# A change to a kernel

A Trainium2 kernel in raw Bass. Each change is traced through the code before it is run; then its result is given, and at the end why.

## The inputs

The reference program's inputs, by name, type and shape:

~~~text
x: float32 [4, 512, 512]
fside_BxSx1_0: float32 [4, 512, 1]
cond_2048: float32 [4, 512]
L1_cond_ada_w: float32 [512, 3072]
L1_cond_ada_b: float32 [3072]
L1_cond_qkv_w: float32 [512, 6144]
L1_cond_qkv_b: float32 [6144]
L1_cond_out_w: float32 [2048, 512]
L1_cond_out_b: float32 [512]
L1_cond_ffn_w1: float32 [512, 2048]
L1_cond_ffn_b1: float32 [2048]
L1_cond_ffn_w2: float32 [2048, 512]
L1_cond_ffn_b2: float32 [512]
~~~

## The kernel

This version passes the check below. Parts that the changes do not touch are left out, as marked.

~~~python
from contextlib import ExitStack
import numpy as np
import concourse.bass as bass
from concourse import mybir
F32 = mybir.dt.float32
F32R = mybir.dt.float32r
I32 = mybir.dt.int32
U16 = mybir.dt.uint16
BF16 = mybir.dt.bfloat16
F16 = mybir.dt.float16
ALU = mybir.AluOpType
ACT = mybir.ActivationFunctionType
AX = mybir.AxisListType
P = 128
B, T, D = 4, 512, 512
H, DH = 16, 128
F = 2048
KTOP = 5120
EPS = 1e-6
SCALE = DH ** -0.5
C = D // P
NT = T // P
KC = F // P
HALF = 1024
QUAD = 4
# ... lines 26 to 28 left out
STEPS = 32
LEVEL = 16
NCOUNT = T * T // P // 2
EXACT = "counts up to 2048 are exact in float16"
FIRST_TOTAL = 5
HEAD_STEPS = H - FIRST_TOTAL
# ... lines 35 to 40 stand in the diff
TOP_BIT = float(1 << (LEVEL - 1))
BIG = float(1 << (LEVEL + 1))
FIRST_V, FIRST_S = 992, 1056
SHORT = P * FIRST_S // 2 - KTOP + 0.5
# ... lines 45 to 60 left out
BACK_LAST = 7
# ... lines 62 to 89 left out
def rows_half(n):
    at = n - unit_half(8, 0)
    return (at // 2, at % 2) if at >= 0 else None
PLACE = places()
PLACES = [(region, half) for region in range(2) for half in range(2)]
def turns():
    turn, uses = {}, dict.fromkeys(PLACES, 0)
    for n in range(NHALF):
        turn[n] = uses[PLACE[n]]
# ... lines 99 to 102 left out
EARLY = 4
# ... lines 104 to 106 left out
DESKS = 3
# ... lines 108 to 110 left out
def mlp_place(n):
    return ("mlp_in", n // 4, n % 4) if n < KC else ("mlp_out", 0, n - KC)
def is_t0(t):
    return isinstance(t, int) and t == 0
def count_split(t):
# ... lines 116 to 121 stand in the diff
    ctx = ExitStack()
    with ctx:
        here = [(nc.sbuf_base + 31) // 32 * 32]
        def at(name, shape, dt, offset):
            return nc.alloc_sbuf_tensor_at(name, shape, dt, offset=offset)
# ... lines 127 to 144 left out
        qk = new("qk", [P, 2, 2, T], F32R)
        act_at = room(2 * KC * T * 4)
# ... lines 147 to 149 left out
        prob = at("prob", [P, NT, T], F32, prob_at)
        xr = at("xr", [P, NT, D], F32, prob_at)
        pt_at = room(2 * NT * T * 4)
        probT = at("probT", [P, 2, NT, T], F32R, pt_at)
        low = at("low", [P, NT * T], F32, pt_at)
        eqm = at("eqm", [P, NT * T], BF16, pt_at + NT * T * 4)
        signs = at("signs", [P, NT * T], BF16, pt_at + NT * T * 6)
        v_at = room(2 * 2 * NT * T * 4)
        v = at("v", [P, 2, 2, NT, QUAD * DH], F32R, v_at)
        yT = at("yT", [P, C, T], F32, v_at)
        gate_row = at("gate_row", [P, 2, D], F32, v_at)
# ... lines 161 to 166 stand in the diff
        passed_at = room(2 * FIRST_S)
        passed_s = at("passed_s", [P, FIRST_S], BF16, passed_at)
        gate_t = at("gate_t", [B * 2 * C, P], F32, passed_at)
        small = new("small", [P, NCOLS], F32)
        ident = new("ident", [P, P], F32)
        ones = new("ones", [P, P], F16)
        minus_half = new("minus_half", [P, P], F16)
        before = new("before", [P, P], F16)
# ... lines 175 to 178 left out
        rowmax = new("rowmax", [P, NT], F32)
        nbias = new("nbias", [P, NT], F32)
        nxmax = new("nxmax", [P, NT], F32)
        nxsum = new("nxsum", [P, NT], F32)
        rowsum = new("rowsum", [P, NT], F32)
        rinv = new("rinv", [P, NT], F32)
# ... lines 185 to 198 left out
        sign_sum = new("sign_sum", [P, 1], F16)
        far_cand = new("far_cand", [P, 1], F32)
        n_eq = new("n_eq", [P, 1], F16)
        need = new("need", [P, 1], F32)
        table = new("table", [P, 1], F32)
        eps = bounds[:, 3:4]
        factor = new("factor", [P, NT], F32)
# ... lines 206 to 211 stand in the diff
        bank = [ctx.enter_context(nc.psum_tensor(f"bank{i}", [P, 512], F32)) for i in range(8)]
        def total(step):
            return bank[6 if step < HEAD_STEPS else 3]
        def sem(name):
            return ctx.enter_context(nc.semaphore(name))
        small_in, ada_in, xn_in, tb_in = sem("small_in"), sem("ada_in"), sem("xn_in"), sem("tb_in")
        xr_in = sem("xr_in")
        raw_in = [sem("raw_in0"), sem("raw_in1")]
        ident_zero, consts_ready = sem("ident_zero"), sem("consts_ready")
        w_hi, w_ready = sem("w_hi"), sem("w_ready")
        w_saved = {place: sem(f"w_saved{place[0]}{place[1]}") for place in PLACES}
        w_in = {place: sem(f"w_in{place[0]}{place[1]}") for place in PLACES}
        ada_done = sem("ada_done")
        q_done, k_done, v_done, pv_done = sem("q_done"), sem("k_done"), sem("v_done"), sem("pv_done")
        q_hi, k_hi, v_hi, o_hi = sem("q_hi"), sem("k_hi"), sem("v_hi"), sem("o_hi")
        q_lo, k_lo, v_lo, o_lo = sem("q_lo"), sem("k_lo"), sem("v_lo"), sem("o_lo")
# ... lines 228 to 233 stand in the diff
        xt_lo0, xm_first = sem("xt_lo0"), sem("xm_first")
        f_done, g_done, h_hi, h_lo = sem("f_done"), sem("g_done"), sem("h_hi"), sem("h_lo")
        gates_turned, gates_copied = sem("gates_turned"), sem("gates_copied")
        y2_half, y2_tile, gated_ready, rows_saved, row_in = (sem("y2_half"), sem("y2_tile"), sem("gated_ready"),
                                                             sem("rows_saved"), sem("row_in"))
        xmax_ready, xexp_done, adj_ready, diag_done = (sem("xmax_ready"), sem("xexp_done"),
                                                       sem("adj_ready"), sem("diag_done"))
        cand_ready, counted_v, counted_s, total_ready = (sem("cand_ready"), sem("counted_v"),
                                                         sem("counted_s"), sem("total_ready"))
        ties_counted, ranks_ready, xm_ready = sem("ties_counted"), sem("ranks_ready"), sem("xm_ready")
        low_scaled = sem("low_scaled")
        signs_summed, far_ready = sem("signs_summed"), sem("far_ready")
        ada_raw, ada_ready = sem("ada_raw"), sem("ada_ready")
        x0_in = [sem(f"x0_in{i}") for i in range(NT)]
        y_added, y2_added = sem("y_added"), sem("y2_added")
# ... lines 249 to 256 left out
        def wait_apart(eng, signal, value):
            eng.wait_ge(signal, value)
            eng.sem_inc(waits_met, 1)
        desk_saved = [sem(f"desk_saved{i}") for i in range(DESKS)]
        def desk(k):
            turn = (k - EARLY) % DESKS
            if turn == 2:
                return qk[:, :, :, :].rearrange("p a s t -> p (a s t)").rearrange("p (s n) -> p s n", s=2)
            at = turn * 2 * HALF
# ... lines 266 to 280 left out
        def _(sp):
# ... lines 282 to 288 left out
            def load_raw(lo, hi, saves=True):
                for k in range(lo, hi):
# ... lines 291 to 295 left out
                    else:
                        at = (by[0] % 2 * 4 + 2 * by[1]) * P
# ... lines 298 to 305 left out
            def load_split(b, n, freed, count):
                wait_apart(sp, freed, count)
                sp.dma_start(w_place(n), scratch[n]).then_inc(w_in[PLACE[n]], 16)
# ... lines 309 to 314 left out
            def load_qk(b, h):
                if h >= 2:
                    load_split(b, qk_half(h), k_done, b * H + (h - 1))
                else:
                    load_split(b, qk_half(h), y2_tile, b * OUT_TILES)
            def load_unit_half(b, u, half):
                n = unit_half(u, half)
                if u == 0:
                    load_split(b, n, v_done, b * H + H)
# ... lines 324 to 330 stand in the diff
                    load_split(b, n, f_done, b * KC + 4 * (u - 5))
                else:
                    load_split(b, n, y2_half, b * OUT_HALVES + (2 * (u - 10) + half + 1))
            def load_unit(b, u):
                for half in range(2):
                    load_unit_half(b, u, half)
            def load_x(b):
                sp.dma_start(rank, seq(x_seq, b)).then_inc(xn_in, 16)
                row = cond[b:b + 1, :] if isinstance(b, int) else cond[bass.ds(b, 1), :]
                sp.dma_start(tb[:, :], row.to_broadcast([P, T])).then_inc(tb_in, 16)
            def load_x_again(b):
                sp.dma_start(xr[:, :, :].rearrange("p i d -> p (i d)"), seq(x_seq, b)).then_inc(xr_in, 16)
            def store(b):
                wait_apart(sp, y2_added, (b + 1) * OUT_TILES)
                sp.dma_start(seq(out_seq, b), x2[:, :, :].rearrange("p i d -> p (i d)"))\
                    .then_inc(out_stored, 16)
            def store_tile(t):
                wait_apart(sp, y2_added, (B - 1) * OUT_TILES + t + 1)
                sp.dma_start(out[B - 1].rearrange("(p i) d -> p i d", p=P)[:, t, :], x2[:, t, :])\
                    .then_inc(out_stored, 16)
            def save_gate_rows():
                wait_apart(sp, gates_copied, 1)
                sp.dma_start(gate_rows, gate_t[:, :]).then_inc(rows_saved, 16)
            def load_gate_row(b):
                wait_apart(sp, y_added, b + 1)
# ... lines 356 to 361 stand in the diff
                    save_split(k)
                wait_apart(sp, xm_ready, 1)
                load_x(1)
                save_gate_rows()
                for i in range(DESKS):
                    sp.wait_ge(desk_saved[i], 16 * len(range(i, len(PRE), DESKS)))
# ... lines 368 to 371 left out
                wait_apart(sp, pt_done, H * NT)
# ... lines 373 to 382 left out
                sp.wait_ge(rows_saved, 16)
# ... lines 384 to 387 left out
                for place in PLACES:
                    sp.wait_ge(w_saved[place], 16 * w_credit(place))
            def sequence(b, last=False):
                load_v(b, 0)
                load_qk(b, 0)
                load_qk(b, 1)
                store(b - 1)
                if not last:
# ... lines 396 to 411 stand in the diff
                load_unit_half(b, 3, 1)
                for u in range(4, 9):
                    load_unit(b, u)
# ... lines 415 to 417 left out
            sp.sem_inc(out_stored, STORE_CREDIT)
            for place in PLACES:
                sp.sem_inc(w_in[place], 16 * w_credit(place))
            for i in range(NT):
                sp.dma_start(rank[:, i * T:(i + 1) * T], x_seq[0][:, i * T:(i + 1) * T]).then_inc(x0_in[i], 16)
            sp.wait_ge(x0_in[NT - 1], 16)
# ... lines 424 to 435 left out
        def _(pool):
# ... lines 437 to 451 left out
            def clear_diagonal(t, *tiles):
                for i in tiles:
                    wait_apart(pool, adj_ready, t * NT + i + 1)
                    nc.gpsimd.affine_select(out=adj[:, i, :], in_=adj[:, i, :], compare_op=ALU.not_equal,
                                            fill=minus_inf, base=-i, pattern=[[1, T]],
                                            channel_multiplier=-NT).then_inc(diag_done, 1)
# ... lines 458 to 478 left out
            def split_on_desk(k):
                if k == HOLD:
                    wait_apart(pool, cand_ready, LEVEL + 1)
                turn = (k - EARLY) // DESKS
# ... lines 483 to 489 left out
            def finish_modulation():
# ... lines 491 to 499 left out
                pool.drain()
# ... lines 501 to 506 left out
            def first_sequence():
                for k in range(AHEAD, NHALF):
                    if ORDER[k] == qk_half(4):
                        clear_diagonal(1, 0, 1)
                    if ORDER[k] == qk_half(5):
                        clear_diagonal(1, 2, 3)
# ... lines 513 to 518 stand in the diff
            for k in range(EARLY):
                split_early(k)
            for k in range(EARLY, AHEAD):
                split_on_desk(k)
# ... lines 523 to 530 stand in the diff
            def topk_exp(t):
                for i in range(NT):
                    act_e.wait_ge(xmax_ready, t * NT + (i + 1))
                    nc.scalar.activation(adj[:, i, :], adj[:, i, :], ACT.Exp, bias=nxmax[:, i:i + 1],
                                         accum_out=nxsum[:, i:i + 1]).then_inc(xexp_done, 1)
            def topk_count(t, step):
                at = count_split(t)
                src = keys16[:, at:, 1] if step < LEVEL else low[:, at:]
                if t == 1 and step == 0:
                    act_e.wait_ge(rows_saved, 16)
                act_e.wait_ge(cand_ready, t * (STEPS + 1) + (step + 1))
                with nc.allow_low_precision(reason=EXACT):
                    nc.scalar.activation(passed_s[:, :2 * NCOUNT - at], src, ACT.Sign, bias=cand[:, :], scale=-1.0,
                                         accum_out=cnt_s[:, :]).then_inc(counted_s, 1)
            def topk_sides(t):
                act_e.wait_ge(cand_ready, t * (STEPS + 1) + STEPS + 1)
                with nc.allow_low_precision(reason=EXACT):
                    nc.scalar.activation(signs[:, :], low[:, :], ACT.Sign, bias=cand[:, :], scale=-1.0,
                                         accum_out=sign_sum[:, :]).then_inc(signs_summed, 1)
# ... lines 550 to 558 left out
            def ln_hi(k, shift, scale1, rows=slice(0, T), root_at=None):
                for c in range(C):
# ... lines 561 to 563 left out
                    nc.scalar.activation(xT[:, 0, c, rows], bank[c][:, rows], ACT.Identity,
                                         bias=shift[:, c:c + 1], scale=scale1[:, c:c + 1]).then_inc(xt_hi, 1)
# ... lines 566 to 589 left out
            def split_unit(b, u, *halves_of_it):
                for half in halves_of_it or (0, 1):
# ... lines 592 to 598 left out
                    elif u < 10:
                        split_hi(b, n, f_done, b * KC + 4 * (u - 5))
                    else:
                        split_hi(b, n, y2_half, b * OUT_HALVES + (2 * (u - 10) + half + 1))
            def v_part(b, idx):
                act_e.wait_ge(v_done, b * H + (idx + 1))
                if b and idx == 0:
# ... lines 606 to 613 stand in the diff
                                     bias=col("bq", h))\
                    .then_inc(q_hi, 1)
                act_e.wait_ge(k_done, b * H + (h + 1))
                nc.scalar.activation(qk[:, 1, 0, :], bank[5 if h else 2][:, :], ACT.Identity,
                                     bias=col("bk", h))\
                    .then_inc(k_hi, 1)
            def head(b, h, last):
                for i in range(NT):
                    if h == 0 and i == 1:
                        split_v(b, 1, 1)
                    act_e.wait_ge(nbias_ready, b * (H * NT) + (h * NT + i + 1))
                    nc.scalar.activation(prob[:, i, :], bank[i][:, :], ACT.Exp, bias=nbias[:, i:i + 1],
                                         scale=SCALE, accum_out=rowsum[:, i:i + 1]).then_inc(exp_done, 1)
                if h + 1 < H:
                    qk_part(b, h + 1)
                if h + 2 < H:
                    split_qk(b, h + 2)
                else:
                    split_unit(b, 1, h - (H - 2))
                for j in range(NT):
                    act_e.wait_ge(pt_done, b * (H * NT) + (h * NT + j + 1))
                    nc.scalar.copy(probT[:, 0, j, :], bank[j][:, :]).then_inc(pt_hi, 1)
                if FIRST_TOTAL <= h + 1 and not last:
                    topk_count(b + 1, h + 1 - FIRST_TOTAL)
                if h + QUAD < H:
                    v_part(b, h + QUAD)
                if h == 0 and not last:
                    topk_exp(b + 1)
                refill(b, h, 0)
                act_e.wait_ge(pv_done, b * H + (h + 1))
# ... lines 644 to 649 stand in the diff
                elif h == 11:
                    split_unit(b, 0, half)
            def sequence(b, last=False):
                split_qk(b, 0)
                split_qk(b, 1)
                for idx in range(3):
                    v_part(b, idx)
                qk_part(b, 0)
                nc.scalar.activation(table[:, :], ident[:, 0:1], ACT.Exp)
# ... lines 659 to 665 stand in the diff
                        if step + 1 < STEPS:
                            topk_count(b + 1, step + 1)
                        else:
                            topk_sides(b + 1)
# ... lines 670 to 675 stand in the diff
                        split_unit(b, 3, r // 2)
                    next_count(("out", 2, r))
                split_unit(b, 4)
                ln_root(b * LNS + 2, 0, NT // 2)
# ... lines 680 to 683 left out
                for n in range(KC + GELU_LAG):
# ... lines 685 to 688 left out
                    act_e.wait_ge(f_done, b * KC + (f + 1))
                    if f >= 4:
                        act_e.wait_ge(h_lo, b * KC + (f - 3))
                    bk = bank[BANKS["mlp_in"][f]]
                    nc.scalar.activation(tmp[:, f % 4, :], bk[:, :], ACT.Gelu,
                                         bias=col("b1", f)).then_inc(g_done, 1)
                    nc.scalar.activation(act[:, 0, f, :], bk[:, :], ACT.Gelu,
                                         bias=col("b1", f)).then_inc(h_hi, 1)
# ... lines 697 to 744 left out
        def _(dve):
            V = nc.vector
# ... lines 747 to 849 left out
            def take_moments(lo, hi, parts):
                dve.drain()
                for i in range(lo, hi):
                    ins = V.bn_aggr(meanvar[:, i, :], stats[:, i, 0:parts, :].rearrange("p a s -> p (a s)"))
# ... lines 854 to 858 left out
            def scale_rows(k, src, lo, hi):
# ... lines 860 to 863 left out
                dve.drain()
                V.scalar_tensor_tensor(newt[:, lo:hi], newt[:, lo:hi], -0.5, var[:, lo:hi], ALU.mult, ALU.mult)
                dve.drain()
                V.scalar_tensor_tensor(rstd[:, lo:hi], newt[:, lo:hi], 1.5, rstd[:, lo:hi], ALU.add, ALU.mult)
                dve.drain()
                for i in range(lo, hi):
                    V.tensor_scalar(z[:, i, :], src[:, i, :], meanvar[:, i, 0:1], rstd[:, i:i + 1],
                                    ALU.subtract, ALU.mult).then_inc(z_ready, 1)
            def modulate_lo(k, rows=slice(0, T), done=xt_lo):
                for c in range(C):
                    dve.wait_ge(xt_full, k * C + (c + 1))
                    dve.wait_ge(xt_hi, k * C + (c + 1))
                    V.tensor_tensor(xT[:, 1, c, rows], tmp[:, c, rows], xT[:, 0, c, rows].bitcast(F32),
                                    ALU.subtract).then_inc(done, 1)
# ... lines 878 to 885 stand in the diff
                dve.wait_ge(q_hi, b * H + (h + 1))
                biased_lo(qk[:, 0, 1, :], bank[4 if h else 1][:, :], col("bq", h), qk[:, 0, 0, :]).then_inc(q_lo, 1)
                dve.wait_ge(k_hi, b * H + (h + 1))
                biased_lo(qk[:, 1, 1, :], bank[5 if h else 2][:, :], col("bk", h), qk[:, 1, 0, :]).then_inc(k_lo, 1)
            def topk_under_head(t, h):
                if h == 0:
                    topk_rowmax(t)
                elif h == 1:
                    topk_adj(t, 0, 2)
                elif h == 2:
                    topk_adj(t, 2, NT)
                    topk_keys(t, 0, 1)
                elif h == 3:
                    topk_keys(t, 1, 3)
                elif h == 4:
                    topk_keys(t, 3, NT)
                    start_level(t, 0)
                elif h >= FIRST_TOTAL:
                    count(t, h + 1 - FIRST_TOTAL)
            def head(b, h, last):
                tile = h * NT
                for i in range(NT + 1):
                    if i < NT:
                        dve.wait_ge(scores, b * (H * NT) + (tile + i + 1))
                        V.reduce_max(rowmax[:, i:i + 1], bank[i][:, :], AX.X)
                    if i:
                        dve.wait_ge(exp_done, b * (H * NT) + (tile + i))
                        V.reciprocal(rinv[:, i - 1:i], rowsum[:, i - 1:i])
                    dve.drain()
                    if i < NT:
                        V.tensor_scalar(nbias[:, i:i + 1], rowmax[:, i:i + 1], -SCALE, None, ALU.mult)\
                            .then_inc(nbias_ready, 1)
                    if i:
                        V.tensor_scalar(prob[:, i - 1, :], prob[:, i - 1, :], rinv[:, i - 1:i], None, ALU.mult)\
                            .then_inc(prob_ready, 1)
                if FIRST_TOTAL <= h and not last:
                    topk_move(b + 1, h - FIRST_TOTAL)
                if h + 1 < H:
                    qk_part(b, h + 1)
                for j in range(NT):
                    dve.wait_ge(pt_hi, b * (H * NT) + (tile + j + 1))
                    V.tensor_tensor(probT[:, 1, j, :], bank[j][:, :], probT[:, 0, j, :].bitcast(F32),
                                    ALU.subtract).then_inc(pt_lo, 1)
                if not last:
                    topk_under_head(b + 1, h)
                if h + QUAD < H:
# ... lines 932 to 937 stand in the diff
            def hidden_lo(b, f):
                dve.wait_ge(h_hi, b * KC + (f + 1))
                V.tensor_tensor(act[:, 1, f, :], tmp[:, f % 4, :], act[:, 0, f, :].bitcast(F32),
                                ALU.subtract).then_inc(h_lo, 1)
            def sequence(b, last=False):
                src = ada[:, 2 * C:6 * C, b] if isinstance(b, int) else \
                    ada[:, 2 * C:6 * C, bass.ds(b, 1)].rearrange("p c a -> p (c a)")
                V.tensor_copy(ada2[:, :], src)
                for idx in range(3):
                    v_part(b, idx)
# ... lines 948 to 954 stand in the diff
                def attn_gate(u, half=0):
                    dve.wait_ge(y_done, b * Y_PIECES + (u + 1 + half))
                    gate(y_gated, u, "ob", ada2[:, 0:C], bank[BANKS["out"][u + half]],
                         ROWS[half] if u == C - 1 else slice(0, T))
                def mlp_finish(t):
                    bk = bank[BANKS["mlp_out"][t]]
                    dve.wait_ge(y2_tile, b * OUT_TILES + (t + 1))
                    V.tensor_tensor(bk[:, :], bk[:, :], gate_row[:, 0, :], ALU.mult)
                    dve.drain()
                    V.tensor_tensor(x2[:, t, :], x2[:, t, :], bk[:, :], ALU.add).then_inc(y2_added, 1)
                def add_gated_bias():
# ... lines 966 to 968 left out
                    dve.drain()
                def add_back(u, base, bk, lo=0, hi=NT):
                    part = slice(u * P, (u + 1) * P)
                    return V.tensor_tensor(x2[:, lo:hi, part], base[:, lo:hi, part],
                                           bank[bk][:, 0:(hi - lo) * P].rearrange("p (i j) -> p i j", i=hi - lo),
                                           ALU.add)
                def attn_add(u, half=0):
                    dve.wait_ge(y_back, b * Y_PIECES + (u + 1 + half))
                    if u < C - 1:
# ... lines 978 to 985 stand in the diff
                    if r in (1, 2):
                        attn_add(r - 1)
                attn_gate(2)
                attn_gate(3, 0)
                attn_add(2)
                attn_add(3, 0)
                dve.drain()
# ... lines 993 to 996 left out
                dve.drain()
# ... lines 998 to 1051 left out
        def _(pe):
            def mm3(dst, w_hi_ap, w_lo_ap, x_hi_ap, x_lo_ap, first, last):
                pe.matmul(dst, w_hi_ap, x_hi_ap, start=first, stop=False)
                pe.matmul(dst, w_hi_ap, x_lo_ap, start=False, stop=False)
                return pe.matmul(dst, w_lo_ap, x_hi_ap, start=False, stop=last)
            def take_total(t, step):
                if is_t0(t) and step:
                    pe.wait_ge(cand_ready, step + 1)
                weight_v, weight_s = (big, minus_half_big) if is_t0(t) else (ones, minus_half)
                if is_t0(t):
                    pe.matmul(total(step)[:, 0:1], big[:, :], offset[:, :], start=True, stop=False)
                pe.wait_ge(counted_v, t * STEPS + (step + 1))
                pe.wait_ge(counted_s, t * STEPS + (step + 1))
                pe.matmul(total(step)[:, 0:1], weight_v[:, :], cnt_v[:, :], start=not is_t0(t), stop=False)
                pe.matmul(total(step)[:, 0:1], weight_s[:, :], cnt_s[:, :], start=False, stop=True)\
                    .then_inc(total_ready, 1)
# ... lines 1068 to 1126 left out
            def v_tile(b, idx):
                q, m = idx // 4, idx % 4
                if idx >= QUAD:
                    pe.wait_ge(v_lo, b * H + idx)
                for c in range(C):
                    if m == 0 and c % 2 == 0:
                        w_wait(pe, b, v_half(q, c // 2))
                    ins = v_mm(bank[7], m, c)
                ins.then_inc(v_done, 1)
            def qk_proj(b, h):
                w_wait(pe, b, qk_half(h))
                for which, done in ((0, q_done), (1, k_done)):
                    bk = bank[(4 if h else 1) + which]
                    if h == 1:
                        pe.wait_ge(v_lo, b * H + (which + 1))
                    for c in range(C):
                        part = slice((h % 2) * HALF + c * 2 * P + which * P, (h % 2) * HALF + c * 2 * P + which * P + P)
                        ins = mm3(bk[:, :], w[:, 1, 0, part], w[:, 1, 1, part], xT[:, 0, c, :], xT[:, 1, c, :],
                                  c == 0, c == C - 1)
                    ins.then_inc(done, 1)
            def head(b, h, last):
                pe.wait_ge(q_lo, b * H + (h + 1))
                pe.wait_ge(k_lo, b * H + (h + 1))
                for i in range(NT):
                    rows = slice(i * P, (i + 1) * P)
# ... lines 1152 to 1163 left out
                for j in range(NT):
                    for i in range(NT):
                        ins = pe.transpose(bank[j][:, i * P:(i + 1) * P], prob[:, i, j * P:(j + 1) * P], ident[:, :])
# ... lines 1167 to 1174 left out
                if m == 0:
                    pe.wait_ge(v_lo, b * H + 4 * (q + 1))
                pe.wait_ge(o_lo, b * H + (h + 1))
                if 0 <= step < HEAD_STEPS and not last:
                    pe.wait_ge(cand_ready, (b + 1) * (STEPS + 1) + (step + 2))
                for j in range(NT):
                    pe.wait_ge(pt_lo, b * (H * NT) + (h * NT + j + 1))
                    part = slice(m * P, (m + 1) * P)
# ... lines 1183 to 1188 stand in the diff
                    bk, at = (BACK_LAST, i - NT // 2) if half else (u, i)
                    ins = pe.transpose(bank[bk][:, at * P:(at + 1) * P], yT[:, u, i * P:(i + 1) * P], ident[:, :])
                ins.then_inc(back, 1)
            def wide(b, phase, u, lo, hi, done, rows=slice(0, T), half=0):
# ... lines 1193 to 1199 stand in the diff
                              act[:, 0, kc, rows], act[:, 1, kc, rows], kc == 0, kc == KC - 1)
                    if kc == KC - 1:
                        ins.then_inc(done, 1)
            def mlp_out(b, last):
                def out_mm(t, kc):
                    region, half = PLACE[unit_half(8 + kc // 4, kc % 4 // 2)]
                    rows = slice(t * P, (t + 1) * P)
                    parts = w[:, region, :, half * HALF:(half + 1) * HALF].rearrange("p a (u k n) -> p a u k n", u=C, k=2)
                    return mm3(bank[BANKS["mlp_out"][t]][:, :], act[:, 0, kc, rows], act[:, 1, kc, rows],
                               parts[:, 0, :, kc % 2, :], parts[:, 1, :, kc % 2, :], kc == 0, kc == KC - 1)
                for kc in range(0, KC - 4, 2):
                    w_wait(pe, b, unit_half(8 + kc // 4, kc % 4 // 2))
                    pe.wait_ge(h_lo, b * KC + (kc + 2))
                    for t in range(OUT_TILES):
# ... lines 1214 to 1216 left out
                        ins = out_mm(t, kc + 1)
# ... lines 1218 to 1224 left out
                for t in range(OUT_TILES):
                    for kc in range(KC - 4, KC):
                        ins = out_mm(t, kc)
                    ins.then_inc(y2_tile, 1)
                    between(b, ("mlp_out", 3, t), last)
            def between(b, place, last):
                if last:
                    return
                if place in SLOTS:
                    take_total(b + 1, SLOTS[place])
                if place == RANK_SLOT:
                    take_ranks(b + 1)
                if place == LN1_SLOT:
                    transpose_z(b * 2 + 2)
            def mlp_in(b, last):
# ... lines 1240 to 1252 left out
                for half in range(2):
                    for c in range(C):
# ... lines 1255 to 1271 left out
                        for f in range(4):
                            ins = mm_lo(f, c, ROWS[half])
# ... lines 1274 to 1276 left out
                for f in range(4, KC):
                    if mlp_in_users(BANKS["mlp_in"][f], f):
                        pe.wait_ge(h_hi, b * KC + mlp_in_users(BANKS["mlp_in"][f], f))
                    for c in range(C):
                        if f % 4 == 0 and c % 2 == 0:
                            w_wait(pe, b, unit_half(4 + f // 4, c // 2))
                        ins = mm(f, c)
                    ins.then_inc(f_done, 1)
                    between(b, ("mlp_in", f // 4, f % 4), last)
            def sequence(b, first=False, last=False):
# ... lines 1287 to 1289 left out
                    pe.wait_ge(y2_added, b * OUT_TILES - 1)
                    first_v_tiles(b)
                qk_proj(b, 0)
                if not first:
# ... lines 1294 to 1307 stand in the diff
                wide(b, "out", 3, 0, KC, y_done, ROWS[0])
                transpose_back(b, 2, y_gated, y_back)
                wide(b, "out", 3, 0, 2, y_done, ROWS[1], 1)
                transpose_back(b, 3, y_gated, y_back, range(0, NT // 2))
                wide(b, "out", 3, 2, KC, y_done, ROWS[1], 1)
# ... lines 1313 to 1318 left out
            for step in range(STEPS):
# ... lines 1320 to 1323 left out
                if step >= ADA_STEP:
                    m = step - ADA_STEP
                    for c in range(C):
                        ins = pe.matmul(bank[0][:, m * B:(m + 1) * B], adaw[:, c, m * P:(m + 1) * P],
# ... lines 1328 to 1385 left out
~~~

## The check

Each version is built for the chip and then run in the instruction-level simulator with its race detector on. The run must end, and the outputs must be finite and agree with the reference within bounds. A version can fail by a data race, a semaphore race, a deadlock, NaN or inf, wrong values, a read of memory that it has not written, or a refusal by the build. The simulator fills memory that was never written with NaN and refuses most reads of bytes that still belong to an earlier tile.

## Change 1, to the kernel above

~~~diff
--- before.py
+++ after.py
@@ -35,6 +35,9 @@
 ROWS = (slice(0, T // 2), slice(T // 2, T))
 Y_PIECES = C + 1
 LNS = 3
+PAIRS = NT // 2
+TURNED_IN_V = 13
+P_UP = float(2.0 ** 15)
 BANKS = {"out": (7, 4, 5, 6, 7), "mlp_out": (4, 5, 6, 7), "mlp_in": (4, 5, 6, 7, 0, 1, 2, 4, 5, 0, 1, 6, 7, 2, 0, 1)}
 def mlp_in_users(bank, before=KC):
     return 1 + max((f for f in range(before) if BANKS["mlp_in"][f] == bank), default=-1)
@@ -116,6 +119,8 @@
     return FIRST_V if is_t0(t) else NCOUNT
 def unit(t, step):
     return UNIT if is_t0(t) and step >= LEVEL else 1.0
+def v_scale(b):
+    return 1.0 if is_first(b) else 1.0 / P_UP
 def is_first(b):
     return isinstance(b, int) and b == 0
 def block_kernel(nc, x, cond, weights, ada_w, cols, out):
@@ -161,6 +166,9 @@
         z = at("z", [P, NT, D], F32, v_at + 8192)
         x2 = at("x2", [P, NT, D], F32, v_at + 16384)
         tmp = at("tmp", [P, 4, T], F32, v_at + 24576)
+        homes = ((act_at + (KC - NT) * T * 4, act_at + (2 * KC - NT) * T * 4), (v_at, v_at + 2 * NT * T * 2))
+        halves16 = [at(f"halves16_{n}", [P, NT, 2, T], F16, home[0]) for n, home in enumerate(homes)]
+        turned16 = [at(f"turned16_{n}", [P, NT, 2 * NT, P], F16, home[1]) for n, home in enumerate(homes)]
         tb = new("tb", [P, T], F32)
         flip = tb[:, :].bitcast(I32)
         passed_v = tb[:, :].bitcast(BF16)
@@ -206,6 +214,10 @@
         gates = new("gates", [P, B, 2, C], F32)
         def col(name, i):
             return small[:, COLS[name][0] + i:COLS[name][0] + i + 1]
+        def halves_of(h):
+            return halves16[h >= TURNED_IN_V]
+        def turned_of(h):
+            return turned16[h >= TURNED_IN_V]
         scratch = nc.dram_tensor("split_weights", (NHALF, P, 2, HALF), F32, kind="Internal").ap()
         gate_rows = nc.dram_tensor("gate_rows", (B * 2 * C, P), F32, kind="Internal").ap()
         by_rows = weights[unit_half(8, 0):unit_half(8, 0) + 8].rearrange("(u j) p n -> j p u n", j=2)
@@ -228,6 +240,8 @@
         scores, nbias_ready, exp_done, prob_ready = (sem("scores"), sem("nbias_ready"),
                                                      sem("exp_done"), sem("prob_ready"))
         pt_done, pt_hi, pt_lo = sem("pt_done"), sem("pt_hi"), sem("pt_lo")
+        rinv_ready, p16_hi, p16_lo = sem("rinv_ready"), sem("p16_hi"), sem("p16_lo")
+        turned_in, widened = sem("turned_in"), sem("widened")
         y_done, y_gated, y_back = sem("y_done"), sem("y_gated"), sem("y_back")
         var_ready, std_ready, z_ready = sem("var_ready"), sem("std_ready"), sem("z_ready")
         zt_done, xt_full, xt_hi, xt_lo = sem("zt_done"), sem("xt_full"), sem("xt_hi"), sem("xt_lo")
@@ -324,7 +338,7 @@
                 elif u == 1:
                     load_split(b, n, k_done, b * H + (H - 1 + half))
                 elif u in (2, 3) and half == 0:
-                    load_split(b, n, pv_done, b * H + (H - 1 + u - 2))
+                    load_split(b, n, pv_done, b * H + (H - 2 if u == 2 else H))
                 elif u < 6:
                     load_split(b, n, y_done, b * Y_PIECES + (u - 1 if u < 5 else Y_PIECES))
                 elif u < 10:
@@ -356,6 +370,16 @@
                 rows = gate_rows.rearrange("(b k) p -> b (k p)", b=B)
                 sp.dma_start(gate_row[:, :, :].rearrange("p k d -> p (k d)"), rows[b:b + 1].to_broadcast([P, 2 * D]))\
                     .then_inc(row_in, 16)
+            def turn(b, h):
+                k = (b - 1) * H + h
+                for pair in range(PAIRS):
+                    if k:
+                        wait_apart(sp, widened, (k - 1) * PAIRS + pair + 1)
+                    wait_apart(sp, p16_lo, k * NT + 2 * (pair + 1))
+                    sp.dma_start_transpose(
+                        turned_of(h)[:, 2 * pair:2 * pair + 2, :, :].rearrange("p i n t -> p (i n) t"),
+                        halves_of(h)[:, 2 * pair:2 * pair + 2, :, :].rearrange("p i a s -> p (i a s)"))\
+                        .then_inc(turned_in, 16)
             def first_sequence():
                 load_raw(2, AHEAD + 2)
                 for k in range(EARLY):
@@ -396,16 +420,20 @@
                     wait_apart(sp, xm_ready, b + 1)
                     load_x(b + 1)
                 for h in range(2, H):
+                    if h >= 3:
+                        turn(b, h - 3)
                     if h % QUAD == 2 and h < 14:
                         load_v(b, h // QUAD + 1)
                     if h == 14:
                         load_unit(b, 0)
                     load_qk(b, h)
+                turn(b, H - 3)
                 load_unit_half(b, 1, 0)
+                turn(b, H - 2)
                 load_unit_half(b, 1, 1)
                 load_unit_half(b, 2, 0)
+                turn(b, H - 1)
                 if not last:
-                    wait_apart(sp, pt_done, b * (H * NT) + H * NT)
                     load_x_again(b + 1)
                 load_unit_half(b, 3, 0)
                 load_unit_half(b, 2, 1)
@@ -513,6 +541,15 @@
                     if ORDER[k] == unit_half(5, 0):
                         first_rows_lo(0)
                     split_lo(k)
+            def widen(b, h):
+                k = (b - 1) * H + h
+                for pair in range(PAIRS):
+                    wait_apart(pool, turned_in, 16 * (k * PAIRS + pair + 1))
+                    pool.wait_ge(pv_done, b * H + h)
+                    rows = slice(2 * pair * P, 2 * (pair + 1) * P)
+                    nc.gpsimd.tensor_copy(
+                        probT[:, :, :, rows].rearrange("p a j (i t) -> p i (a j) t", i=2),
+                        turned_of(h)[:, 2 * pair:2 * pair + 2, :, :]).then_inc(widened, 1)
             clear_diagonal(0, *range(NT))
             pool.wait_ge(cand_ready, 1)
             scale_low()
@@ -523,8 +560,10 @@
             finish_modulation()
             first_sequence()
             for b in range(1, B):
-                if b < B - 1:
-                    clear_diagonal(b + 1, *range(NT))
+                for h in range(H):
+                    widen(b, h)
+                    if b < B - 1 and h < 2:
+                        clear_diagonal(b + 1, 2 * h, 2 * h + 1)
                 first_rows_lo(b)
         @block.scalar
         def _(act_e):
@@ -606,8 +645,10 @@
                     act_e.wait_ge(y2_added, b * OUT_TILES)
                 if idx == QUAD:
                     act_e.wait_ge(out_stored, b * 16 + STORE_CREDIT)
+                if b and idx in (2 * QUAD, 3 * QUAD):
+                    act_e.wait_ge(pv_done, b * H + idx - QUAD)
                 bk = bank[4 + idx] if idx < 4 else bank[7]
-                nc.scalar.copy(v[:, (idx // 4) % 2, 0, idx % 4, :], bk[:, :]).then_inc(v_hi, 1)
+                nc.scalar.mul(v[:, (idx // 4) % 2, 0, idx % 4, :], bk[:, :], v_scale(b)).then_inc(v_hi, 1)
             def qk_part(b, h):
                 act_e.wait_ge(q_done, b * H + (h + 1))
                 nc.scalar.activation(qk[:, 0, 0, :], bank[4 if h else 1][:, :], ACT.Identity,
@@ -644,6 +685,31 @@
                 nc.scalar.activation(act[:, 0, h, :], bank[6][:, :], ACT.Identity, bias=col("bv", h))\
                     .then_inc(o_hi, 1)
                 refill(b, h, 1)
+            def head_turned(b, h, last):
+                k = (b - 1) * H + h
+                for i in range(NT):
+                    act_e.wait_ge(nbias_ready, b * (H * NT) + (h * NT + i + 1))
+                    nc.scalar.activation(prob[:, i, :], bank[i][:, :], ACT.Exp, bias=nbias[:, i:i + 1],
+                                         scale=SCALE, accum_out=rowsum[:, i:i + 1]).then_inc(exp_done, 1)
+                if k:
+                    act_e.wait_ge(turned_in, 16 * k * PAIRS)
+                for i in range(NT):
+                    act_e.wait_ge(rinv_ready, k * PAIRS + i // 2 + 1)
+                    nc.scalar.mul(halves_of(h)[:, i, 0, :], prob[:, i, :], rinv[:, i:i + 1]).then_inc(p16_hi, 1)
+                if h + 1 < H:
+                    qk_part(b, h + 1)
+                if FIRST_TOTAL <= h + 1 and not last:
+                    topk_count(b + 1, h + 1 - FIRST_TOTAL)
+                if h + QUAD < H:
+                    v_part(b, h + QUAD)
+                if h == 0 and not last:
+                    topk_exp(b + 1)
+                if h:
+                    o_part(b, h - 1)
+            def o_part(b, h):
+                act_e.wait_ge(pv_done, b * H + (h + 1))
+                nc.scalar.activation(act[:, 0, h, :], bank[6][:, :], ACT.Identity, bias=col("bv", h))\
+                    .then_inc(o_hi, 1)
             def refill(b, h, half):
                 if h in (3, 7):
                     split_v(b, h // QUAD + 2, half)
@@ -659,7 +725,10 @@
                 split_v(b, 1, 0)
                 v_part(b, 3)
                 for h in range(H):
-                    head(b, h, last)
+                    if is_first(b):
+                        head(b, h, last)
+                    else:
+                        head_turned(b, h, last)
                 def next_count(place):
                     step = SLOTS.get(place)
                     if not last and step is not None:
@@ -670,6 +739,8 @@
                 split_unit(b, 2, 0)
                 next_count(("out", 1, 2))
                 next_count(("out", 1, 3))
+                if not is_first(b):
+                    o_part(b, H - 1)
                 split_unit(b, 2, 1)
                 for r in range(4):
                     if r % 2 == 0:
@@ -878,8 +949,9 @@
             def v_part(b, idx):
                 dve.wait_ge(v_hi, b * H + (idx + 1))
                 bk = bank[4 + idx] if idx < 4 else bank[7]
-                V.tensor_tensor(v[:, (idx // 4) % 2, 1, idx % 4, :], bk[:, :],
-                                v[:, (idx // 4) % 2, 0, idx % 4, :].bitcast(F32), ALU.subtract).then_inc(v_lo, 1)
+                V.scalar_tensor_tensor(v[:, (idx // 4) % 2, 1, idx % 4, :], bk[:, :], v_scale(b),
+                                       v[:, (idx // 4) % 2, 0, idx % 4, :].bitcast(F32), ALU.mult, ALU.subtract)\
+                    .then_inc(v_lo, 1)
             def biased_lo(dst, src, bias, hi):
                 return V.scalar_tensor_tensor(dst, src, bias, hi.bitcast(F32), ALU.add, ALU.subtract)
             def qk_part(b, h):
@@ -932,6 +1004,38 @@
                     v_part(b, h + QUAD)
                 dve.wait_ge(o_hi, b * H + (h + 1))
                 biased_lo(act[:, 1, h, :], bank[6][:, :], col("bv", h), act[:, 0, h, :]).then_inc(o_lo, 1)
+            def head_turned(b, h, last):
+                k = (b - 1) * H + h
+                for i in range(NT):
+                    dve.wait_ge(scores, b * (H * NT) + (h * NT + i + 1))
+                    V.reduce_max(rowmax[:, i:i + 1], bank[i][:, :], AX.X)
+                    dve.drain()
+                    V.tensor_scalar(nbias[:, i:i + 1], rowmax[:, i:i + 1], -SCALE, None, ALU.mult)\
+                        .then_inc(nbias_ready, 1)
+                if FIRST_TOTAL <= h and not last:
+                    topk_move(b + 1, h - FIRST_TOTAL)
+                for pair in range(PAIRS):
+                    two = slice(2 * pair, 2 * pair + 2)
+                    dve.wait_ge(exp_done, b * (H * NT) + h * NT + 2 * pair + 2)
+                    V.tensor_scalar(rowsum[:, two], rowsum[:, two], 1.0 / P_UP, None, ALU.mult)
+                    dve.drain()
+                    V.reciprocal(rinv[:, two], rowsum[:, two]).then_inc(rinv_ready, 1)
+                dve.drain()
+                for i in range(NT):
+                    dve.wait_ge(p16_hi, k * NT + i + 1)
+                    V.scalar_tensor_tensor(halves_of(h)[:, i, 1, :], prob[:, i, :], rinv[:, i:i + 1],
+                                           halves_of(h)[:, i, 0, :], ALU.mult, ALU.subtract).then_inc(p16_lo, 1)
+                if h + 1 < H:
+                    qk_part(b, h + 1)
+                if not last:
+                    topk_under_head(b + 1, h)
+                if h + QUAD < H:
+                    v_part(b, h + QUAD)
+                if h:
+                    o_part(b, h - 1)
+            def o_part(b, h):
+                dve.wait_ge(o_hi, b * H + (h + 1))
+                biased_lo(act[:, 1, h, :], bank[6][:, :], col("bv", h), act[:, 0, h, :]).then_inc(o_lo, 1)
             def gate(gated, u, bias, gates, bk, rows=slice(0, T)):
                 V.tensor_scalar(yT[:, u, rows], bk[:, rows], col(bias, u), gates[:, u:u + 1],
                                 ALU.add, ALU.mult).then_inc(gated, 1)
@@ -948,7 +1052,10 @@
                 qk_part(b, 0)
                 v_part(b, 3)
                 for h in range(H):
-                    head(b, h, last)
+                    if is_first(b):
+                        head(b, h, last)
+                    else:
+                        head_turned(b, h, last)
                 def step_at(place):
                     if not last and place in SLOTS:
                         topk_step(b + 1, SLOTS[place])
@@ -978,8 +1085,12 @@
                         return add_back(u, xm, u)
                     return add_back(u, xm, BACK_LAST if half else u, half * NT // 2, (half + 1) * NT // 2)
                 step_at(("out", 1, 2))
-                attn_gate(0)
+                if is_first(b):
+                    attn_gate(0)
                 step_at(("out", 1, 3))
+                if not is_first(b):
+                    o_part(b, H - 1)
+                    attn_gate(0)
                 attn_gate(1)
                 for r in range(4):
                     step_at(("out", 2, r))
@@ -1183,6 +1294,44 @@
                     ins = mm3(bank[6][:, :], v[:, q % 2, 0, j, part], v[:, q % 2, 1, j, part],
                               probT[:, 0, j, :], probT[:, 1, j, :], j == 0, j == NT - 1)
                 ins.then_inc(pv_done, 1)
+            def head_turned(b, h, last):
+                pe.wait_ge(q_lo, b * H + (h + 1))
+                pe.wait_ge(k_lo, b * H + (h + 1))
+                if h:
+                    pe.wait_ge(exp_done, b * (H * NT) + h * NT)
+                for i in range(NT):
+                    rows = slice(i * P, (i + 1) * P)
+                    mm3(bank[i][:, :], qk[:, 0, 0, rows], qk[:, 0, 1, rows], qk[:, 1, 0, :], qk[:, 1, 1, :],
+                        True, True).then_inc(scores, 1)
+                step = h - FIRST_TOTAL
+                if 0 <= step < HEAD_STEPS and not last:
+                    pe.wait_ge(o_lo, b * H + h)
+                    take_total(b + 1, step)
+                if h + 1 < H:
+                    qk_proj(b, h + 1)
+                if h + QUAD < H:
+                    v_tile(b, h + QUAD)
+                elif h < H - 1:
+                    if h == H - QUAD:
+                        pe.wait_ge(v_lo, b * H + H)
+                    wide(b, "out", 0, 3 * (h + QUAD - H), 3 * (h + QUAD - H) + 3, y_done)
+                else:
+                    wide(b, "out", 0, 9, KC - 2, y_done)
+                if h:
+                    attend(b, h - 1, step if not last else -1)
+            def attend(b, h, step):
+                q, m = h // QUAD, h % QUAD
+                if m == 0:
+                    pe.wait_ge(v_lo, b * H + 4 * (q + 1))
+                pe.wait_ge(o_lo, b * H + (h + 1))
+                if 0 <= step < HEAD_STEPS:
+                    pe.wait_ge(cand_ready, (b + 1) * (STEPS + 1) + (step + 2))
+                pe.wait_ge(widened, ((b - 1) * H + h + 1) * PAIRS)
+                for j in range(NT):
+                    part = slice(m * P, (m + 1) * P)
+                    ins = mm3(bank[6][:, :], v[:, q % 2, 0, j, part], v[:, q % 2, 1, j, part],
+                              probT[:, 0, j, :], probT[:, 1, j, :], j == 0, j == NT - 1)
+                ins.then_inc(pv_done, 1)
             def transpose_back(b, u, gated, back, tiles=range(NT), half=0):
                 pe.wait_ge(gated, b * Y_PIECES + (u + 1 + half))
                 for i in tiles:
@@ -1193,7 +1342,7 @@
                 for kc in range(lo, hi):
                     if kc % 8 == 0:
                         w_wait(pe, b, unit_half(u, kc // 8))
-                    if kc >= KC - 2:
+                    if kc >= KC - 3:
                         pe.wait_ge(o_lo, b * H + (kc + 2))
                     part = slice(kc * P, (kc + 1) * P)
                     ins = mm3(bank[BANKS[phase][u + half]][:, rows], w[:, u % 2, 0, part], w[:, u % 2, 1, part],
@@ -1294,14 +1443,31 @@
                     pe.wait_ge(y2_added, b * OUT_TILES)
                 v_tile(b, 3)
                 for h in range(H):
-                    head(b, h, last)
-                wide(b, "out", 1, 8, 10, y_done)
-                wide(b, "out", 0, KC - 1, KC, y_done)
-                between(b, ("out", 1, 2), last)
-                wide(b, "out", 1, 10, KC, y_done)
-                between(b, ("out", 1, 3), last)
+                    if first:
+                        head(b, h, last)
+                    else:
+                        head_turned(b, h, last)
+                if first:
+                    wide(b, "out", 1, 8, 10, y_done)
+                    wide(b, "out", 0, KC - 1, KC, y_done)
+                    between(b, ("out", 1, 2), last)
+                    wide(b, "out", 1, 10, KC, y_done)
+                    between(b, ("out", 1, 3), last)
+                else:
+                    wide(b, "out", 1, 0, 6, y_done)
+                    pe.wait_ge(exp_done, b * (H * NT) + H * NT)
+                    between(b, ("out", 1, 2), last)
+                    wide(b, "out", 1, 6, 12, y_done)
+                    between(b, ("out", 1, 3), last)
+                    wide(b, "out", 1, 12, KC - 1, y_done)
+                    wide(b, "out", 0, KC - 2, KC - 1, y_done)
+                    attend(b, H - 1, -1)
+                    wide(b, "out", 2, 0, 3, y_done)
+                    wide(b, "out", 0, KC - 1, KC, y_done)
+                    wide(b, "out", 1, KC - 1, KC, y_done)
+                parts = (0, 4, 8, 12, KC) if first else (3, 6, 10, 13, KC)
                 for r in range(4):
-                    wide(b, "out", 2, 4 * r, 4 * r + 4, y_done)
+                    wide(b, "out", 2, parts[r], parts[r + 1], y_done)
                     if r < 2:
                         transpose_back(b, r, y_gated, y_back)
                     between(b, ("out", 2, r), last)
~~~

### Trace

1. Hunks in order.
- Constants: `PAIRS` = 2, `TURNED_IN_V` = 13, `P_UP` = 2^15; `v_scale(b)` is 1 or 2^-15.
- SBUF views: `halves16` and `turned16` (8192 bytes each), home 0 in `act`, home 1 in `v`; the helpers `halves_of` and `turned_of`.
- Semaphores: `rinv_ready`, `p16_hi`, `p16_lo`, `turned_in`, `widened`.
- SP: unit 2 half 0 waits `pv_done` H-2; `turn` issues two transposing DMAs per head; the `pt_done` wait before `load_x_again` goes.
- Pool: `widen` copies into `probT`; the `clear_diagonal` calls are interleaved.
- ACT, DVE, PE: `head_turned`, a delayed `o_part` and `attend`; `v` scaled; the `wide` pieces regrouped; the o_lo test lowered to `KC - 3`.

2. Homes. `act` rows 12 to 15 span 4·512·4 = 8192 bytes in each half, so home 0 fits. Home 1 is `v` slot 0: hi at `v_at`, lo at `v_at + 8192`.
Is slot 0 dead at h = 13? It holds heads 8 to 11. ACT's `o_part(b, 11)`, run in head 12, waits `pv_done` b·16+12, so `attend(11)` has finished. `o_part(12)` overwrites `act[:, 0, 12]` only after `pv_done` 13, and `attend(12)` waits `widened`, which follows the transposes. Both homes close.

3. Shapes. One `turn` input is [128, 2·2·512 = 2048] float16, and its output is [128, 16, 128]. Block i·8 + a·4 + j matches `turned16`'s [i, n = a·4+j, t]. `widen` maps (i t) to query columns and (a j) to `probT`'s two middle dims, whose strides merge. Float16 is a 2-byte type, the destination is SBUF and the issuer is SP, as the Trainium skill's page "DMA: Bandwidth & Descriptors" requires. The Pool copy touches SBUF only.

4. Values. `rinv` = 2^15/rowsum, so hi is at most 32768, inside float16. lo is the remainder, and `v` carries 2^-15 in both hi and lo: `bank * v_scale - hi`. The product is unscaled before `bv` is added. No value fault.

5. Does PE `take_total` deadlock on `o_lo` b·16+h? The old `head` waits `o_lo` b·H+(h+1) before its own PV product, so the count carries one initial credit. The value b·16+h therefore means heads up to h-2. At h = 5 that is head 3, attended in head 4. It closes. `wide` at kc = 13 waits b·16+15, which is head 13, attended in `head_turned(14)`; kc = 15 waits b·16+17, head 15, after `attend(b, H - 1, -1)`. Both can be met.

6. SP order. At loop index h, `turn(b, h - 3)` precedes `load_qk(b, h)`. For h = 6, `turn(3)` needs `p16_lo` of head 3 and `widened` of head 2, which needs `pv_done` for heads 0 and 1. PE meets `v_tile(8)` in head 4, before `attend(3)`, and nothing in `turn(3)` needs that. At the end, `turn(13)`, unit 1 half 0, `turn(14)`, unit 1 half 1, then unit 2 half 0 on `pv_done` 14. `attend(13)` sits in PE head 14 after kc 6 to 8, so unit 0 half 0 has been read. Unit 3 half 0 waits `pv_done` 16, after kc < 15 of unit 1. No cycle appears.

7. Reuse of `probT`. `widen` waits `pv_done` b·16+h, all earlier heads. `low`, `eqm` and `signs` share these bytes. The previous top-k on DVE precedes the `p16_lo` that gates the transpose. In the other direction DVE's `o_part(b, H - 1)` precedes the ("out", 2, r) steps. If the omitted `SLOTS` placed step 16 earlier this would matter; with `HEAD_STEPS` = 11 and two slots before `o_part`, steps 11 and 12 are the natural ones.

8. `prob` to `xr`. The last `turn` waits `p16_lo` 16(k)-style: k·4+4, DVE's last read of `prob`. ACT's reads precede through `p16_hi`. The removed `pt_done` wait is covered.

9. PSUM. Scores of head h wait `exp_done` for h·4, which follows DVE's `reduce_max`. Bank 6 passes from total to PV through `cand_ready` step+2; bank 3 is taken after `exp_done` H·NT. ACT's slot reuse at idx 8 and 12 waits `pv_done` 4 and 8; `attend(3)` and `attend(7)` need no later V part. These close.

10. `turned_in`. The writer is
`for pair in range(PAIRS): ... sp.dma_start_transpose(...).then_inc(turned_in, 16)`
and the reader is
`wait_apart(pool, turned_in, 16 * (k * PAIRS + pair + 1))`.
At b = 1, h = 0, k = 0: pair 0 waits `p16_lo` 2 and is issued; pair 1 waits `p16_lo` 4 and is issued. Does anything make pair 1 wait for pair 0's completion? Its only waits are `widened` (skipped at k = 0) and `p16_lo`. Neither follows pair 0's DMA: DVE's lo parts 3 and 4 depend on `p16_hi`, and ACT's wait on `turned_in` stands before all four halves of the head. So both DMAs can be in flight on one semaphore.

11. Pool's first wait is `turned_in` >= 16. The DMA page of the Trainium skill says a DMA's 16 arrives as separate +1 writes from up to 16 engines, and that with two DMAs in flight on one semaphore a wait for the earlier one can be met by the later one's increments. It also says completion is not FIFO per issuing engine. So 16 can be a mix of pairs 0 and 1, and `widen` may read half-landed `turned16` rows. A middle trip, k = 5: `widened` >= 9 and 10 cover head 4 only, and Pool waits 176 and 192; the first is again ambiguous. The last trip, k = 47, waits 1520 and 1536, with the same ambiguity at 1520.

12. Across heads there is no such mix: `p16_lo` of head h follows ACT's `act_e.wait_ge(turned_in, 16 * k * PAIRS)`, a full count. Only the first of each two waits is open. The surrounding kernel uses `raw_in0`/`raw_in1`, one `x0_in` per tile, one `w_in` per place and one `desk_saved` per desk, all of which avoid this pattern.

13. Weighing. Shapes, lifetimes, banks and the wait cycle close as far as printed. The open fault is the intermediate wait on `turned_in`, first met at b = 1, head 0, and independent of omitted lines because both waits in `turn` are printed. The two unordered increments that can meet one wait are a semaphore race; the possible early read of `turned16` follows from it. The forecast is a semaphore race, with some doubt over whether the detector treats transposes on one queue as ordered.

Verdict before the run: it fails with a semaphore race (chance of passing: 27 in 100).

### Result

The version failed with a semaphore race.

~~~text
SemaphoreRace: Pool (I-1531) waits for semaphore $142 turned_in >= 16, which can be met by SP (I-411) (incremented it to 16) and also by SP (I-414) (incremented it to 32): on hardware the wait may pass after either.
~~~

## Trying a fix

Steps 10 and 11 found it: Pool's wait for `turned_in` >= 16 is pair 0's at k = 0, and I-411 and I-414 are the two unordered SP transposes. Each pair needs its own semaphore; ACT's full-count wait must then check both.

~~~diff
--- before.py
+++ after.py
@@ -242,5 +242,5 @@
         pt_done, pt_hi, pt_lo = sem("pt_done"), sem("pt_hi"), sem("pt_lo")
         rinv_ready, p16_hi, p16_lo = sem("rinv_ready"), sem("p16_hi"), sem("p16_lo")
-        turned_in, widened = sem("turned_in"), sem("widened")
+        turned_in, widened = [sem(f"turned_in{pair}") for pair in range(PAIRS)], sem("widened")
         y_done, y_gated, y_back = sem("y_done"), sem("y_gated"), sem("y_back")
         var_ready, std_ready, z_ready = sem("var_ready"), sem("std_ready"), sem("z_ready")
@@ -380,5 +380,5 @@
                         turned_of(h)[:, 2 * pair:2 * pair + 2, :, :].rearrange("p i n t -> p (i n) t"),
                         halves_of(h)[:, 2 * pair:2 * pair + 2, :, :].rearrange("p i a s -> p (i a s)"))\
-                        .then_inc(turned_in, 16)
+                        .then_inc(turned_in[pair], 16)
             def first_sequence():
                 load_raw(2, AHEAD + 2)
@@ -545,5 +545,5 @@
                 k = (b - 1) * H + h
                 for pair in range(PAIRS):
-                    wait_apart(pool, turned_in, 16 * (k * PAIRS + pair + 1))
+                    wait_apart(pool, turned_in[pair], 16 * (k + 1))
                     pool.wait_ge(pv_done, b * H + h)
                     rows = slice(2 * pair * P, 2 * (pair + 1) * P)
@@ -693,5 +693,6 @@
                                          scale=SCALE, accum_out=rowsum[:, i:i + 1]).then_inc(exp_done, 1)
                 if k:
-                    act_e.wait_ge(turned_in, 16 * k * PAIRS)
+                    for pair in range(PAIRS):
+                        act_e.wait_ge(turned_in[pair], 16 * k)
                 for i in range(NT):
                     act_e.wait_ge(rinv_ready, k * PAIRS + i // 2 + 1)
~~~

Each semaphore now has at most one transpose in flight. Head k's transpose of a pair waits for `widened` of that pair in head k-1, after Pool's wait, and for `p16_lo`, after ACT's wait. Counts become 16·(k+1) and 16·k. One more semaphore is needed, and the number of `wait_apart` calls is unchanged. The main risk is a second fault that the first one hid, in `SLOTS` or in the reuse of `probT`. Chance of passing: 77 in 100.

The patched version failed with a data race.

~~~text
RaceCondition: Single-core race (core 0)
WRITE(rinv_90) without proper synchronization with prior op READ(rinv_90) which is DVE instruction #838, but this WRITE is only synchronized with DVE instructions through #837.
Prior Instruction I-6101 : DVE TensorScalarPtr wait:S[p16_hi]>=5 out=[dt.float16@halves16_0_69_set+512:[[4096, 128], [1, 512]]] in=[dt.float32@prob_57_set:[[2048, 128], [1, 512]], dt.float32@rinv_90_set:[[4, 128], [1, 1]], dt.float16@halves16_0_69_set:[[4096, 128], [1, 512]]] op0=AluOpType.mult reverse0=False op1=AluOpType.subtract reverse1=False apply_transpose=False is_tensor_scalar_addr=False is_scalar_tensor_tensor=True is_tensor_tensor_scan=False negate_second_output=False  update:S[p16_lo]++1
Current Instruction I-6113 : DVE Reciprocal wait:S[xexp_done]>=10 out=[dt.float32@rinv_90_set:[[4, 128], [1, 2]]] in=[dt.float32@nxsum_88_set:[[4, 128], [1, 2]]] 
~~~

### A second try, on top of the first

The run no longer reports `turned_in`; a fault that the race hid now shows. I-6101 waits for `p16_hi` >= 5, that is k = 1, i = 0, so b = 1, head 1: DVE's lo part reads `rinv[:, 0:1]`. I-6113 writes two columns of `rinv` from `nxsum` after `xexp_done` >= 10 = 2·4 + 2, so it is likely in the left-out body of `topk_adj(2, 0, 2)`. The old head's `pt_hi` waits followed `prob_ready` through PE and ACT; `head_turned` dropped them, and its last printed drain stands before the lo loop. DVE must finish its reads before `topk_under_head`. A drain there also covers columns 2 and 3, which head 2's `topk_adj(t, 2, NT)` likely writes.

~~~diff
--- before.py
+++ after.py
@@ -1030,4 +1030,5 @@
                     qk_part(b, h + 1)
                 if not last:
+                    dve.drain()
                     topk_under_head(b + 1, h)
                 if h + QUAD < H:
~~~

The drain stands between all four lo parts and every top-k write under a turned head, so the Reciprocal follows the reads of `rinv`. ACT's reads are already covered by the `p16_hi` waits, and the next head drains before its own reciprocal. No count changes and no wait is added, so no deadlock arises from it. The remaining risk is a later hidden race, at the shared bytes of `probT` or in the regrouped output pieces. Chance of passing: 73 in 100.

The patched version passed the check.

The run confirms both orders as the checker sees them, though the patched version was not run on a chip. The patch cures both faults. The drain also makes DVE finish `qk_part` before top-k work.

The drain does not precede "every top-k write under a turned head": `topk_move(b + 1, h - FIRST_TOTAL)` stands before the lo loop. That PE waits for `prob_ready`, and that `topk_adj` writes `rinv`, are guesses at left-out lines.

## Why change 1 failed

The rule that decides the first fault is in the message and in the Trainium skill's DMA page: a completion arrives as separate engine increments, and two DMAs in flight on one semaphore can together fill an earlier wait's count. The change itself brought in `turned_in`, so no older line protected it. With one semaphore per pair, `widened` keeps the next transpose of that pair behind Pool's wait.

The second fault has its own rule: program order on DVE is not enough for the checker. A write over a tile that an earlier DVE instruction reads must follow that read's completion, through a drain or a chain of semaphores. The old head had drains between its tiles, and its `pt_hi` waits likely closed such a chain.

By the DMA page a chip could be harmed by the first fault: `widen` could copy rows of `turned16` that had not landed into `probT` (not run). The run does not show whether a chip would meet the second fault.

The trace in hindsight. The forecast was right about the first failure. Steps 10 and 11 decided it and hold. The message settles the doubt in step 13: the checker does not treat two transposes from SP as completing in order.

The trace missed the second fault. Step 13 let lifetimes close as far as printed, but no step followed `rinv` from the lo parts to the top-k work under the same head. The write itself likely lies in left-out lines; that `head_turned` has no drain after its lo loop can be seen in the diff.

Step 7 leaned on the left-out `SLOTS`, step 5 inferred an initial `o_lo` credit that no printed line sets, and step 12 spoke of `raw_in` and `desk_saved`, whose uses are partly left out. The patched version passed without a change at any of these.

To carry over. When a change issues two DMAs on one semaphore and a consumer waits for the first one's count, check that the second is issued only after that wait is met or after the first DMA has completed; otherwise wait for the full count of both, or give each DMA that may be in flight its own semaphore. When a change removes waits from an engine's stream, check which reuse of a tile they had ordered, on that same engine as well as across engines.
